# A change to a kernel

A Trainium2 kernel in raw Bass. Each change is traced through the code before it is run; then its result is given, and at the end why.

## The inputs

From the reference program:

~~~python
kernel_name = 'mk_dlrm_tower_d1_rec_r8_a5f555'
~~~

The reference program's inputs, by name, type and shape:

~~~text
dense_ctx: float32 [2048, 16]
ids: int32 [2048, 32]
tbl_0: float32 [1000, 64]
tbl_1: float32 [125000, 64]
tbl_2: float32 [1250, 64]
tbl_3: float32 [12500, 64]
tbl_4: float32 [12500, 64]
tbl_5: float32 [1250, 64]
tbl_6: float32 [1000, 64]
tbl_7: float32 [1000, 64]
tbl_8: float32 [12500, 64]
tbl_9: float32 [12500, 64]
tbl_10: float32 [125000, 64]
tbl_11: float32 [12500, 64]
tbl_12: float32 [125000, 64]
tbl_13: float32 [12500, 64]
tbl_14: float32 [1250, 64]
tbl_15: float32 [1000, 64]
tbl_16: float32 [1250, 64]
tbl_17: float32 [1250, 64]
tbl_18: float32 [12500, 64]
tbl_19: float32 [1000, 64]
tbl_20: float32 [12500, 64]
tbl_21: float32 [1000, 64]
tbl_22: float32 [1000, 64]
tbl_23: float32 [1000, 64]
tbl_24: float32 [1000, 64]
tbl_25: float32 [1000, 64]
tbl_26: float32 [1250, 64]
tbl_27: float32 [1250, 64]
tbl_28: float32 [1000, 64]
tbl_29: float32 [1000, 64]
tbl_30: float32 [1000, 64]
tbl_31: float32 [1000, 64]
W_top1: float32 [544, 512]
b_top1: float32 [512]
W_top2: float32 [512, 256]
b_top2: float32 [256]
W_top3: float32 [256, 1]
L0_rec_kernels: float32 [496, 64, 64]
~~~

## The kernel

This version passes the check below.

~~~python
import concourse.bass as bass
from concourse import mybir
from contextlib import ExitStack
P = 128
BATCH, FIELDS, DIM = 2048, 32, 64
DENSE = 16
N1, N2 = 512, 256
COUPLES = FIELDS // 2
TILE = 512
TILES = BATCH // TILE
ROWSETS = TILE // P
GATHER_SLOTS = 4
Y_SLOTS = 3
PROD_SLOTS = 4
QUADS = 4
STACK_SLOTS = 4
UNITS_PER_CHUNK = 64
RAW_CHUNKS = 16
RAW_SLOTS = 4
def interaction_units():
    units = []
    for i in range(FIELDS - 2, -1, -1):
        couples = list(range((i + 1) // 2 if i % 2 else i // 2, COUPLES))
        if i % 2 == 0:
            couples.reverse()
        units += [(i, m) for m in couples]
    for j in range(0, len(units), 2):
        if units[j][1] > units[j + 1][1]:
            units[j], units[j + 1] = units[j + 1], units[j]
    return units
def single(unit):
    return unit[0] == 2 * unit[1]
UNITS = interaction_units()
PAIRS = FIELDS * (FIELDS - 1) // 2
BLOCKS = 2 * len(UNITS)
CHUNKS = len(UNITS) // UNITS_PER_CHUNK
RAW_BLOCKS = BLOCKS // RAW_CHUNKS
def plan():
    ends = {UNITS[u][0]: u // 2 for u in range(len(UNITS))}
    for u, (i, _) in enumerate(UNITS):
        ends[i] = max(ends[i], u // 2)
    begins_last = min(u for u, (i, _) in enumerate(UNITS) if i == 0) // 2
    order = [("field", FIELDS - 1 - STACK_SLOTS)]
    group = 0
    for j in range(len(UNITS) // 2):
        if j == begins_last:
            order.append(("fields",))
        order.append(("product", j))
        order += [("field", i - STACK_SLOTS) for i in range(FIELDS - 2, STACK_SLOTS - 1, -1) if ends[i] == j]
        if j % 2 == 1 and j >= 3:
            order.append(("sum", group))
            group += 1
        for n in range(3):
            if j == begins_last + 1 + 2 * n:
                order.append(("next", FIELDS - 1 - n))
    order.append(("sum", group))
    order.append(("next", FIELDS - STACK_SLOTS))
    return order, begins_last
ORDER, FIELDS_AT = plan()
N_PROD = len(UNITS) // 2
N_GROUPS = N_PROD // 2
GROUPS_PER_CHUNK = UNITS_PER_CHUNK // QUADS
N_Y = N_PROD + 1
assert N_Y % Y_SLOTS == 0 and N_PROD % PROD_SLOTS == 0 and ORDER.count(("sum", N_GROUPS - 1)) == 1
def y_at(j):
    return j + (j >= FIELDS_AT)
def last_use(m):
    return max(u // 2 for u, (_, c) in enumerate(UNITS) if c == m)
def split_places():
    at, done = [], -1
    for what in ORDER:
        if what[0] == "product":
            done = what[1]
        elif what[0] in ("field", "next"):
            at.append([what, done])
    places = {}
    for n, (what, done) in enumerate(at):
        latest = at[n + 1][1] if n + 1 < len(at) else N_PROD - 1
        if what[0] == "field":
            latest = min(latest, min(u for u, (i, _) in enumerate(UNITS) if i == what[1]) // 2 - 1)
        places.setdefault(min(done + 1, max(latest, done)), []).append(what)
    return places
SPLITS = split_places()
def z_row(u):
    c, r = divmod(u, UNITS_PER_CHUNK)
    s, q = divmod(r, QUADS)
    return c, 32 * q + 2 * s
def field_row(f):
    s, q = divmod(f // 2, QUADS)
    return 32 * q + 2 * s + f % 2
DENSE_ROW = 2 * (COUPLES // QUADS)
EVACS = [*range(CHUNKS - 1), CHUNKS, CHUNKS - 1]
N_EVACS = len(EVACS)
J1, J2 = N1 // P, N2 // P
MLP_STEPS = [(layer, b, j) for layer, n in ((1, J1), (2, J2), (3, 1)) for b in range(2) for j in range(n)]
MLP = len(MLP_STEPS)
MLP_PASSES = TILES // 2
def mlp_at(layer, b, j):
    return MLP_STEPS.index((layer, b, j))
def tower_program(nc, dense_t, ids, tables, pair_k, w1, b1, w2, b2, w3, sums, out):
    f32, f32r, i32 = mybir.dt.float32, mybir.dt.float32r, mybir.dt.int32
    ACT = mybir.ActivationFunctionType
    ALU = mybir.AluOpType
    with ExitStack() as ctx:
        def sb(name, shape, dt):
            return ctx.enter_context(nc.sbuf_tensor(name, shape, dt))
        def bank(name, shape):
            return ctx.enter_context(nc.psum_tensor(name, shape, f32))
        def sem(name):
            return ctx.enter_context(nc.semaphore(name))
        k_split = sb("k_split", [P, BLOCKS, DIM], f32r)
        x_hi = sb("x_hi", [P, STACK_SLOTS, TILE], f32r)
        x_lo = sb("x_lo", [P, STACK_SLOTS, TILE], f32r)
        xt = sb("xt", [P, COUPLES, TILE], f32)
        prod = sb("prod", [P, PROD_SLOTS, 2 * TILE], f32)
        rows = sb("rows", [P, GATHER_SLOTS, ROWSETS, 2, DIM], f32)
        twice = sb("twice", [P, 2, ROWSETS, 2, DIM], f32)
        sums_sb = sb("sums_sb", [P, TILE], f32)
        ids_now = sb("ids_now", [P, ROWSETS * FIELDS], i32)
        ones_strip = sb("ones_strip", [P, 62], f32)
        ident = sb("ident", [P, P], f32)
        b1_sb = sb("b1_sb", [P, J1], f32)
        b2_sb = sb("b2_sb", [P, J2], f32)
        w3_sb = sb("w3_sb", [P, J2], f32)
        xt_flat = xt[:, :, :].rearrange("p m b -> p (m b)")
        raw_cols = RAW_BLOCKS * DIM
        raw = [xt_flat[0:DIM, r * raw_cols:(r + 1) * raw_cols].rearrange("p (k e) -> p k e", e=DIM)
               for r in range(RAW_SLOTS)]
        prod_flat = prod[:, :, :].rearrange("p s b -> p (s b)").rearrange("p (s b) -> p s b", b=TILE)
        rows_flat = rows[:, :, :, :, :].rearrange("p s c h d -> p (s c h d)").rearrange(
            "p (s b) -> p s b", b=TILE)
        w1_sb = xt[:, COUPLES - CHUNKS - 1:COUPLES, :]
        w2_sb = twice[:, :, :, :, :].rearrange("p h c a d -> p (h c a d)").rearrange("p (k n) -> p k n", k=J1)
        h_in_first = COUPLES - 2 * (CHUNKS + 1)
        h_in = [xt[:, h_in_first:h_in_first + CHUNKS + 1, :], prod_flat[:, 0:CHUNKS + 1, :]]
        h1 = [xt[:, J2:J2 + J1, :], rows_flat]
        h2 = [xt[:, 0:J2, :], prod_flat[:, CHUNKS + 1:CHUNKS + 1 + J2, :]]
        y_sb = [prod_flat[0:1, CHUNKS + 1 + J2, :], sums_sb[0:1, :]]
        y_banks = [bank(f"y{i}", [P, 2, TILE]) for i in range(Y_SLOTS)]
        acc = bank("acc", [P, TILE])
        x_bank = bank("x_bank", [P, TILE])
        mlp_bank = [y_banks[b // 2][:, b % 2, :] for b in range(2 * Y_SLOTS)] + [acc[:], x_bank[:]]
        ids_loaded = sem("ids_loaded")
        ident_zeroed = sem("ident_zeroed")
        strip_zeroed = sem("strip_zeroed")
        consts_made = sem("consts_made")
        raw_loaded = [sem(f"raw_loaded{r}") for r in range(RAW_SLOTS)]
        k_high = sem("k_high")
        k_ready = sem("k_ready")
        pool_passed = sem("pool_passed")
        gathered = [sem(f"gathered{s}") for s in range(GATHER_SLOTS)]
        doubled = sem("doubled")
        transposed = sem("transposed")
        x_copied = sem("x_copied")
        x_split = sem("x_split")
        y_full = sem("y_full")
        y_free = sem("y_free")
        summed = sem("summed")
        acc_read = sem("acc_read")
        stored = sem("stored")
        small_loaded = sem("small_loaded")
        weights_loaded = sem("weights_loaded")
        h_loaded = [sem(f"h_loaded{b}") for b in range(2)]
        mlp_done = sem("mlp_done")
        mlp_read = sem("mlp_read")
        out_stored = [sem(f"out_stored{b}") for b in range(2)]
        block = ctx.enter_context(nc.Block())
        def before(t, n):
            return (t + 1) * n
        ROWS_IN = COUPLES // GATHER_SLOTS * ROWSETS * 2 * 16
        def nth(f):
            return FIELDS - 1 - f
        @block.gpsimd
        def _(pool):
            pool.memset(ident[:], 0.0).then_inc(ident_zeroed, 1)
            pool.wait_ge(ident_zeroed, 1)
            pool.affine_select(out=ident[:], in_=ident[:], compare_op=ALU.not_equal, fill=1.0, base=0,
                               pattern=[[-1, P]], channel_multiplier=1).then_inc(consts_made, 1)
            with pool.Fori(0, TILES) as t:
                pool.dma_start(ids_now[:], ids[:, bass.ds(t, 1), :].rearrange("p o n -> p (o n)")
                               ).then_inc(ids_loaded, 16)
                pool.wait_ge(ids_loaded, 16 * (t + 1))
                pool.sem_inc(pool_passed, 1)
                for k in range(COUPLES):
                    m, s = COUPLES - 1 - k, k % GATHER_SLOTS
                    pool.wait_ge(doubled, before(t, FIELDS) + 2 * (k - GATHER_SLOTS) + 2)
                    pool.sem_inc(pool_passed, 1)
                    for h in (1, 0):
                        for c in range(ROWSETS):
                            f = 2 * m + h
                            pool.indirect_dma_start(
                                out=rows[:, s, c, h, :], out_offset=None, in_=tables[f],
                                in_offset=bass.IndirectOffsetOnAxis(
                                    ap=ids_now[:, c * FIELDS + f:c * FIELDS + f + 1], axis=0)
                            ).then_inc(gathered[s], 16)
                for s in range(GATHER_SLOTS):
                    pool.wait_ge(gathered[s], before(t, ROWS_IN))
                    pool.sem_inc(pool_passed, 1)
        @block.sync
        def _(sp):
            for r in range(RAW_CHUNKS):
                if r >= RAW_SLOTS:
                    sp.wait_ge(k_ready, r - RAW_SLOTS + 1)
                sp.dma_start(raw[r % RAW_SLOTS],
                             pair_k[:, r * raw_cols:(r + 1) * raw_cols].rearrange("p (k e) -> p k e", e=DIM)
                             ).then_inc(raw_loaded[r % RAW_SLOTS], 16)
            sp.dma_start(b1_sb[:], b1).then_inc(small_loaded, 16)
            sp.dma_start(b2_sb[:], b2).then_inc(small_loaded, 16)
            sp.dma_start(w3_sb[:], w3).then_inc(small_loaded, 16)
            def store_sums(t, n):
                if EVACS[n] == CHUNKS:
                    sp.wait_ge(y_free, before(t, N_Y) + FIELDS_AT + 1)
                else:
                    sp.wait_ge(acc_read, before(t, CHUNKS) + EVACS[n] + 1)
                sp.dma_start(sums[EVACS[n], :, bass.ds(t * TILE, TILE)], sums_sb[:]).then_inc(stored, 16)
            with sp.Fori(0, TILES - 1) as t:
                for n in range(N_EVACS):
                    store_sums(t, n)
            t = TILES - 1
            for n in range(N_EVACS - 1):
                store_sums(t, n)
            sp.wait_ge(transposed, TILES * FIELDS)
            sp.dma_start(w2_sb, w2).then_inc(weights_loaded, 16)
            sp.wait_ge(y_free, before(t, N_Y) + y_at(last_use(COUPLES - CHUNKS - 1)) + 1)
            sp.dma_start(w1_sb, w1).then_inc(weights_loaded, 16)
            def load_h(n, b):
                cols = bass.ds(n * TILE, TILE)
                lo, hi = DENSE_ROW, DENSE_ROW + DENSE
                sp.dma_start(h_in[b][:, 0:CHUNKS, :], sums[0:CHUNKS, :, cols].rearrange("c p b -> p c b")
                             ).then_inc(h_loaded[b], 16)
                sp.dma_start(h_in[b][0:lo, CHUNKS, :], sums[CHUNKS, 0:lo, cols]).then_inc(h_loaded[b], 16)
                sp.dma_start(h_in[b][lo:hi, CHUNKS, :], dense_t[:, cols]).then_inc(h_loaded[b], 16)
                sp.dma_start(h_in[b][hi:P, CHUNKS, :], sums[CHUNKS, hi:P, cols]).then_inc(h_loaded[b], 16)
            sp.wait_ge(y_free, before(t, N_Y) + y_at(last_use(h_in_first)) + 1)
            sp.wait_ge(stored, 16 * (N_EVACS + 1))
            load_h(0, 0)
            store_sums(t, N_EVACS - 1)
            sp.wait_ge(summed, before(t, N_GROUPS) + N_GROUPS)
            sp.wait_ge(stored, 16 * (TILES * N_EVACS + 1))
            load_h(1, 1)
            with sp.Fori(1, MLP_PASSES) as i:
                for b in range(2):
                    sp.wait_ge(mlp_done, i * MLP + mlp_at(1, b, J1 - 1) + 1)
                    load_h(2 * i + b, b)
        @block.scalar
        def _(act):
            act.sem_inc(acc_read, CHUNKS)
            act.sem_inc(stored, 16)
            act.sem_inc(doubled, FIELDS)
            act.sem_inc(mlp_read, MLP)
            for b in range(2):
                act.sem_inc(out_stored[b], 16)
            def double(t, f):
                k, s = nth(f) // 2, nth(f) // 2 % GATHER_SLOTS
                act.wait_ge(gathered[s], ROWS_IN * t + (k // GATHER_SLOTS + 1) * (ROWSETS * 32))
                nc.scalar.copy(twice[:, f % 2, :, :, :],
                               rows[:, s, :, f % 2:f % 2 + 1, :].to_broadcast([P, ROWSETS, 2, DIM])
                               ).then_inc(doubled, 1)
            def copy_field(t, f):
                act.wait_ge(transposed, FIELDS * t + nth(f) + 1)
                nc.scalar.copy(x_hi[:, f % STACK_SLOTS, :], x_bank[:]).then_inc(x_copied, 1)
                act.wait_ge(y_free, before(t, N_Y) - N_Y + y_at(last_use(f // 2)) + 1)
                part = slice(DIM * (f % 2), DIM * (f % 2) + DIM)
                nc.scalar.copy(xt[part, f // 2, :], x_bank[part, :]).then_inc(x_copied, 1)
            for r in range(RAW_CHUNKS):
                act.wait_ge(raw_loaded[r % RAW_SLOTS], 16 * (r // RAW_SLOTS + 1))
                nc.scalar.copy(k_split[0:DIM, r * RAW_BLOCKS:(r + 1) * RAW_BLOCKS, :], raw[r % RAW_SLOTS]
                               ).then_inc(k_high, 1)
            double(0, FIELDS - 1)
            double(0, FIELDS - 2)
            act.wait_ge(k_ready, RAW_CHUNKS)
            for f in range(FIELDS - 1, FIELDS - 1 - STACK_SLOTS, -1):
                copy_field(0, f)
                double(0, f - 2)
            with act.Fori(0, TILES) as t:
                for what in ORDER:
                    if what[0] == "field":
                        f = what[1]
                        copy_field(t, f)
                        if f >= 2:
                            double(t, f - 2)
                        else:
                            with act.If(t < TILES - 1):
                                double(t + 1, f - 2 + FIELDS)
                    elif what[0] == "next":
                        with act.If(t < TILES - 1):
                            copy_field(t + 1, what[1])
                            double(t + 1, what[1] - 2)
                    elif what[0] == "sum" and what[1] % GROUPS_PER_CHUNK == GROUPS_PER_CHUNK - 1:
                        act.wait_ge(summed, before(t, N_GROUPS) + what[1] + 1)
                        n = EVACS.index(what[1] // GROUPS_PER_CHUNK)
                        act.wait_ge(stored, 16 * (t * N_EVACS + n + 1))
                        nc.scalar.copy(sums_sb[:], acc[:]).then_inc(acc_read, 1)
            act.wait_ge(y_free, before(TILES - 1, N_Y) + N_Y)
            act.wait_ge(summed, before(TILES - 1, N_GROUPS) + N_GROUPS)
            act.wait_ge(stored, 16 * (TILES * N_EVACS + 1))
            act.wait_ge(small_loaded, 48)
            with act.Fori(0, MLP_PASSES) as i:
                for n, (layer, b, j) in enumerate(MLP_STEPS):
                    act.wait_ge(mlp_done, before(i, MLP) + n + 1)
                    src = mlp_bank[n % 8]
                    if layer == 1:
                        nc.scalar.activation(h1[b][:, j, :], src, ACT.Relu, bias=b1_sb[:, j:j + 1]
                                             ).then_inc(mlp_read, 1)
                    elif layer == 2:
                        nc.scalar.activation(h2[b][:, j, :], src, ACT.Relu, bias=b2_sb[:, j:j + 1]
                                             ).then_inc(mlp_read, 1)
                    else:
                        act.wait_ge(out_stored[b], 16 * (i + 1))
                        nc.scalar.copy(y_sb[b], src[0:1, :]).then_inc(mlp_read, 1)
                        act.wait_ge(mlp_read, before(i, MLP) + n + 1)
                        act.dma_start(out[0:1, bass.ds((2 * i + b) * TILE, TILE)], y_sb[b]
                                      ).then_inc(out_stored[b], 16)
            for b in range(2):
                act.wait_ge(out_stored[b], 16 * (MLP_PASSES + 1))
        @block.vector
        def _(dve):
            dve.memset(ones_strip[:], 0.0).then_inc(strip_zeroed, 1)
            dve.wait_ge(strip_zeroed, 1)
            dve.memset(ones_strip[0:DIM, 30:31], 1.0).then_inc(consts_made, 1)
            dve.memset(ones_strip[DIM:P, 31:32], 1.0).then_inc(consts_made, 1)
            dve.sem_inc(y_free, N_Y)
            for r in range(RAW_CHUNKS):
                blocks = slice(r * RAW_BLOCKS, (r + 1) * RAW_BLOCKS)
                dve.wait_ge(k_high, r + 1)
                nc.vector.tensor_tensor(k_split[DIM:P, blocks, :], raw[r % RAW_SLOTS],
                                        k_split[0:DIM, blocks, :], ALU.subtract).then_inc(k_ready, 1)
            def split_field(t, f):
                dve.wait_ge(x_copied, 2 * (FIELDS * t + nth(f)) + 2)
                nc.vector.tensor_tensor(x_lo[:, f % STACK_SLOTS, :], x_bank[:],
                                        x_hi[:, f % STACK_SLOTS, :], ALU.subtract).then_inc(x_split, 1)
            for f in range(FIELDS - 1, FIELDS - 1 - STACK_SLOTS, -1):
                split_field(0, f)
            with dve.Fori(0, TILES) as t:
                for j in range(N_PROD):
                    if j == FIELDS_AT:
                        dve.wait_ge(y_full, before(t, N_Y) + FIELDS_AT + 1)
                        dve.wait_ge(stored, 16 * (t * N_EVACS + CHUNKS))
                        nc.vector.tensor_copy(sums_sb[:], y_banks[FIELDS_AT % Y_SLOTS][:, 0, :]
                                              ).then_inc(y_free, 1)
                    dve.wait_ge(y_full, before(t, N_Y) + y_at(j) + 1)
                    dve.wait_ge(summed, before(t, N_GROUPS) + (j - PROD_SLOTS) // 2 + 1)
                    m0, m1 = UNITS[2 * j][1], UNITS[2 * j + 1][1]
                    x = xt[:, m0:m0 + 2, :] if m1 > m0 else xt[:, m0:m0 + 1, :].to_broadcast([P, 2, TILE])
                    nc.vector.tensor_tensor(prod[:, j % PROD_SLOTS, :].rearrange("p (a b) -> p a b", a=2),
                                            y_banks[y_at(j) % Y_SLOTS][:, :, :], x, ALU.mult
                                            ).then_inc(y_free, 1)
                    for kind, f in SPLITS.get(j, ()):
                        if kind == "field":
                            split_field(t, f)
                        else:
                            with dve.If(t < TILES - 1):
                                split_field(t + 1, f)
        @block.tensor
        def _(pe):
            pe.sem_inc(y_full, N_Y)
            pe.sem_inc(summed, N_GROUPS)
            pe.sem_inc(mlp_done, MLP)
            pe.wait_ge(consts_made, 3)
            def transpose_field(t, f):
                pe.wait_ge(doubled, before(t, FIELDS) + nth(f) + 1)
                if not (isinstance(t, int) and t == 0 and f == FIELDS - 1):
                    pe.wait_ge(x_split, FIELDS * t + nth(f))
                for c in range(ROWSETS):
                    last = nc.tensor.transpose(x_bank[:, P * c:P * c + P],
                                               twice[:, f % 2, c, :, :].rearrange("p a d -> p (a d)"), ident[:])
                last.then_inc(transposed, 1)
            def multiply_units(t, j, fresh):
                y = y_banks[y_at(j) % Y_SLOTS]
                pe.wait_ge(y_free, before(t, N_Y) + y_at(j) - Y_SLOTS + 1)
                for a in range(2):
                    u = 2 * j + a
                    i = UNITS[u][0]
                    if i in fresh:
                        fresh.discard(i)
                        pe.wait_ge(x_split, FIELDS * t + nth(i) + 1)
                    if 2 * u % RAW_BLOCKS == 0:
                        pe.wait_ge(k_ready, 2 * u // RAW_BLOCKS + 1)
                    k_unit = k_split[:, 2 * u:2 * u + 2, :].rearrange("p a e -> p (a e)")
                    for x, first in ((x_hi, True), (x_lo, False)):
                        last = nc.tensor.matmul(y[:, a, :], k_unit, x[:, i % STACK_SLOTS, :],
                                                start=first, stop=not first)
                last.then_inc(y_full, 1)
            def sum_group(t, g):
                c, s = divmod(g, GROUPS_PER_CHUNK)
                if s == 0:
                    pe.wait_ge(acc_read, before(t, CHUNKS) + c)
                pe.wait_ge(y_free, before(t, N_Y) + y_at(2 * g + 1) + 1)
                for q in range(QUADS):
                    last = nc.tensor.matmul(
                        acc[32 * q:32 * q + 32, :], ones_strip[:, 30 - 2 * s:62 - 2 * s],
                        prod[:, (2 * g + q // 2) % PROD_SLOTS, (q % 2) * TILE:(q % 2 + 1) * TILE],
                        start=s == 0, stop=s == GROUPS_PER_CHUNK - 1)
                last.then_inc(summed, 1)
            def sum_fields(t):
                pe.wait_ge(x_split, FIELDS * t + nth(0) + 1)
                pe.wait_ge(y_free, before(t, N_Y) + FIELDS_AT - Y_SLOTS + 1)
                for s in range(COUPLES // QUADS):
                    for q in range(QUADS):
                        last = nc.tensor.matmul(y_banks[FIELDS_AT % Y_SLOTS][32 * q:32 * q + 32, 0, :],
                                                ones_strip[:, 30 - 2 * s:62 - 2 * s],
                                                xt[:, QUADS * s + q, :],
                                                start=s == 0, stop=s == COUPLES // QUADS - 1)
                last.then_inc(y_full, 1)
            for f in range(FIELDS - 1, FIELDS - 1 - STACK_SLOTS, -1):
                transpose_field(0, f)
            with pe.Fori(0, TILES) as t:
                fresh = set(range(FIELDS - 1))
                for what in ORDER:
                    if what[0] == "field":
                        transpose_field(t, what[1])
                    elif what[0] == "next":
                        with pe.If(t < TILES - 1):
                            transpose_field(t + 1, what[1])
                    elif what[0] == "product":
                        multiply_units(t, what[1], fresh)
                    elif what[0] == "sum":
                        sum_group(t, what[1])
                    else:
                        sum_fields(t)
            pe.wait_ge(y_free, before(TILES - 1, N_Y) + N_Y)
            pe.wait_ge(weights_loaded, 32)
            pe.wait_ge(small_loaded, 48)
            with pe.Fori(0, MLP_PASSES) as i:
                for n, (layer, b, j) in enumerate(MLP_STEPS):
                    if layer == 1 and j == 0:
                        pe.wait_ge(h_loaded[b], 64 * (i + 1))
                    elif layer == 2 and j == 0:
                        pe.wait_ge(mlp_read, before(i, MLP) + mlp_at(1, b, J1 - 1) + 1)
                    elif layer == 3:
                        pe.wait_ge(mlp_read, before(i, MLP) + mlp_at(2, b, J2 - 1) + 1)
                    if n == 6:
                        pe.wait_ge(acc_read, before(TILES - 1, CHUNKS) + CHUNKS)
                    held = n - 8 if n >= 8 else max(x for x in range(MLP) if x % 8 == n) - MLP
                    pe.wait_ge(mlp_read, before(i, MLP) + held + 1)
                    w, x, k = ((w1_sb, h_in, CHUNKS + 1), (w2_sb, h1, J1), (None, h2, J2))[layer - 1]
                    dst = mlp_bank[n % 8] if layer < 3 else mlp_bank[n % 8][0:1, :]
                    for c in range(k):
                        lhs = w3_sb[:, c:c + 1] if layer == 3 else w[:, c, j * P:(j + 1) * P]
                        last = nc.tensor.matmul(dst, lhs, x[b][:, c, :], start=c == 0, stop=c == k - 1)
                    last.then_inc(mlp_done, 1)
def kernel(**inputs):
    import numpy as np
    import concourse.bacc as bacc
    from concourse.bass_utils import run_bass_kernel_spmd
    f32 = mybir.dt.float32
    nc = bacc.Bacc("TRN2", target_bir_lowering=False, num_devices=1)
    arrays = {}
    def dram_in(name, a):
        a = np.ascontiguousarray(a)
        arrays[name] = a
        return nc.dram_tensor(name, a.shape, mybir.dt.from_np(a.dtype), kind="ExternalInput").ap()
    ids = np.asarray(inputs["ids"]).reshape(TILES, ROWSETS, P, FIELDS).transpose(2, 0, 1, 3)
    ids = ids.reshape(P, TILES, ROWSETS * FIELDS)
    index = {}
    for i in range(FIELDS):
        for j in range(i + 1, FIELDS):
            index[(i, j)] = len(index)
    pair_k = np.asarray(inputs["L0_rec_kernels"])
    k = np.zeros((DIM, BLOCKS, DIM), pair_k.dtype)
    w_top1 = np.asarray(inputs["W_top1"])
    w1 = np.zeros((CHUNKS + 1, P, N1), w_top1.dtype)
    for u, (i, m) in enumerate(UNITS):
        c, row = z_row(u)
        for h in ((1,) if single((i, m)) else (0, 1)):
            k[:, 2 * u + h] = pair_k[index[(i, 2 * m + h)]]
            w1[c, row + h] = w_top1[FIELDS + index[(i, 2 * m + h)]]
    for f in range(FIELDS):
        w1[CHUNKS, field_row(f)] = w_top1[f]
    w1[CHUNKS, DENSE_ROW:DENSE_ROW + DENSE] = w_top1[FIELDS + PAIRS:]
    args = [
        dram_in("dense_t", np.asarray(inputs["dense_ctx"]).T),
        dram_in("ids", ids),
        [dram_in(f"tbl_{f}", np.asarray(inputs[f"tbl_{f}"])) for f in range(FIELDS)],
        dram_in("pair_k", k.reshape(DIM, BLOCKS * DIM)),
        dram_in("w1", w1.transpose(1, 0, 2)),
        dram_in("b1", np.asarray(inputs["b_top1"]).reshape(J1, P).T),
        dram_in("w2", np.asarray(inputs["W_top2"]).reshape(J1, P, N2).transpose(1, 0, 2)),
        dram_in("b2", np.asarray(inputs["b_top2"]).reshape(J2, P).T),
        dram_in("w3", np.asarray(inputs["W_top3"]).reshape(J2, P).T),
        nc.dram_tensor("sums", (CHUNKS + 1, P, BATCH), f32).ap(),
        nc.dram_tensor("out", (1, BATCH), f32, kind="ExternalOutput").ap(),
    ]
    tower_program(nc, *args)
    r = run_bass_kernel_spmd(nc, [arrays], core_ids=[0])
    return r.results[0]["out"].reshape(BATCH, 1)
~~~

## The check

Each version is built for the chip and then run in the instruction-level simulator with its race detector on. The run must end, and the outputs must be finite and agree with the reference within bounds. A version can fail by a data race, a semaphore race, a deadlock, NaN or inf, wrong values, a read of memory that it has not written, or a refusal by the build. The simulator fills memory that was never written with NaN and refuses most reads of bytes that still belong to an earlier tile. The race detector takes semaphore waits and drains, with what follows from them, as order. Queue order serves between TensorE's matmuls and transposes, except in the row-tile case below; on another engine it does not order a compute instruction's write after an earlier compute instruction's read, whatever the distance. It also counts as data races, when nothing orders them, two engines on one PSUM bank and 32-partition quadrant, reads included; two matmuls from different row tiles of one tiling mode into one bank and quadrant; and two Pool instructions in which different Q7 cores both read or both write the same 16 partitions, the cores being counted from each operand's start partition. A wait on an engine's compute instruction covers its earlier compute instructions. Most reads of SBUF or PSUM bytes last written under another tensor's name are refused, padding included.

## Change 1, to the kernel above

~~~diff
--- before.py
+++ after.py
@@ -1,6 +1,6 @@
 import concourse.bass as bass
 from concourse import mybir
-from contextlib import ExitStack
+from contextlib import ExitStack, nullcontext
 P = 128
 BATCH, FIELDS, DIM = 2048, 32, 64
 DENSE = 16
@@ -10,7 +10,8 @@
 TILES = BATCH // TILE
 ROWSETS = TILE // P
 GATHER_SLOTS = 4
-Y_SLOTS = 3
+Y_SLOTS = 2
+X_BANKS = 3
 PROD_SLOTS = 4
 QUADS = 4
 STACK_SLOTS = 4
@@ -35,52 +36,53 @@
 BLOCKS = 2 * len(UNITS)
 CHUNKS = len(UNITS) // UNITS_PER_CHUNK
 RAW_BLOCKS = BLOCKS // RAW_CHUNKS
+def last_product(wanted):
+    return max(u // 2 for u, unit in enumerate(UNITS) if wanted(*unit))
+def last_of_step(i):
+    return last_product(lambda a, _: a == i)
+def last_of_couple(m):
+    return last_product(lambda _, b: b == m)
+def first_of_step(i):
+    return min(u for u, unit in enumerate(UNITS) if unit[0] == i) // 2
+N_PROD = len(UNITS) // 2
+N_GROUPS = N_PROD // 2
+GROUPS_PER_CHUNK = UNITS_PER_CHUNK // QUADS
+FIELDS_AT = first_of_step(0)
+AHEAD = 6
+assert N_PROD % Y_SLOTS == 0 and N_PROD % PROD_SLOTS == 0 and (FIELDS + 1) % X_BANKS == 0
 def plan():
-    ends = {UNITS[u][0]: u // 2 for u in range(len(UNITS))}
-    for u, (i, _) in enumerate(UNITS):
-        ends[i] = max(ends[i], u // 2)
-    begins_last = min(u for u, (i, _) in enumerate(UNITS) if i == 0) // 2
-    order = [("field", FIELDS - 1 - STACK_SLOTS)]
+    lows = {0: [FIELDS - STACK_SLOTS, FIELDS - STACK_SLOTS - 1]}
+    order = [("high", FIELDS - STACK_SLOTS), ("high", FIELDS - STACK_SLOTS - 1)]
     group = 0
-    for j in range(len(UNITS) // 2):
-        if j == begins_last:
+    for j in range(N_PROD):
+        if j == FIELDS_AT:
             order.append(("fields",))
         order.append(("product", j))
-        order += [("field", i - STACK_SLOTS) for i in range(FIELDS - 2, STACK_SLOTS - 1, -1) if ends[i] == j]
+        if j == FIELDS_AT + 1:
+            order.append(("read fields",))
+        order += [("low", f) for f in lows.pop(j, ())]
+        for i in range(FIELDS - 2, 0, -1):
+            if last_of_step(i) == j:
+                f = i - STACK_SLOTS
+                if f >= 0:
+                    order.append(("high", f))
+                    lows.setdefault(max(j, min(j + 1, first_of_step(f) - 1)), []).append(f)
+                if 0 <= f - 1 < FIELDS - AHEAD:
+                    order.append(("transpose", f - 1))
         if j % 2 == 1 and j >= 3:
             order.append(("sum", group))
             group += 1
-        for n in range(3):
-            if j == begins_last + 1 + 2 * n:
-                order.append(("next", FIELDS - 1 - n))
+        for n, step in enumerate((1, 2, 3, 4, 6)):
+            if j == FIELDS_AT + step:
+                order.append(("transpose", 2 * FIELDS - 1 - n))
+                if n < STACK_SLOTS - 1:
+                    order.append(("high", 2 * FIELDS - 1 - n))
+                    lows.setdefault(j + 1, []).append(2 * FIELDS - 1 - n)
     order.append(("sum", group))
-    order.append(("next", FIELDS - STACK_SLOTS))
-    return order, begins_last
-ORDER, FIELDS_AT = plan()
-N_PROD = len(UNITS) // 2
-N_GROUPS = N_PROD // 2
-GROUPS_PER_CHUNK = UNITS_PER_CHUNK // QUADS
-N_Y = N_PROD + 1
-assert N_Y % Y_SLOTS == 0 and N_PROD % PROD_SLOTS == 0 and ORDER.count(("sum", N_GROUPS - 1)) == 1
-def y_at(j):
-    return j + (j >= FIELDS_AT)
-def last_use(m):
-    return max(u // 2 for u, (_, c) in enumerate(UNITS) if c == m)
-def split_places():
-    at, done = [], -1
-    for what in ORDER:
-        if what[0] == "product":
-            done = what[1]
-        elif what[0] in ("field", "next"):
-            at.append([what, done])
-    places = {}
-    for n, (what, done) in enumerate(at):
-        latest = at[n + 1][1] if n + 1 < len(at) else N_PROD - 1
-        if what[0] == "field":
-            latest = min(latest, min(u for u, (i, _) in enumerate(UNITS) if i == what[1]) // 2 - 1)
-        places.setdefault(min(done + 1, max(latest, done)), []).append(what)
-    return places
-SPLITS = split_places()
+    order.append(("transpose", 2 * FIELDS - AHEAD))
+    assert not lows
+    return order
+ORDER = plan()
 def z_row(u):
     c, r = divmod(u, UNITS_PER_CHUNK)
     s, q = divmod(r, QUADS)
@@ -138,8 +140,9 @@
         y_sb = [prod_flat[0:1, CHUNKS + 1 + J2, :], sums_sb[0:1, :]]
         y_banks = [bank(f"y{i}", [P, 2, TILE]) for i in range(Y_SLOTS)]
         acc = bank("acc", [P, TILE])
-        x_bank = bank("x_bank", [P, TILE])
-        mlp_bank = [y_banks[b // 2][:, b % 2, :] for b in range(2 * Y_SLOTS)] + [acc[:], x_bank[:]]
+        x_banks = [bank(f"x{i}", [P, TILE]) for i in range(X_BANKS)]
+        mlp_bank = [y_banks[b // 2][:, b % 2, :] for b in range(2 * Y_SLOTS)] + \
+            [x[:] for x in x_banks] + [acc[:]]
         ids_loaded = sem("ids_loaded")
         ident_zeroed = sem("ident_zeroed")
         strip_zeroed = sem("strip_zeroed")
@@ -151,11 +154,13 @@
         gathered = [sem(f"gathered{s}") for s in range(GATHER_SLOTS)]
         doubled = sem("doubled")
         transposed = sem("transposed")
-        x_copied = sem("x_copied")
-        x_split = sem("x_split")
+        xt_copied = sem("xt_copied")
+        high_made = sem("high_made")
+        x_free = sem("x_free")
         y_full = sem("y_full")
         y_free = sem("y_free")
         summed = sem("summed")
+        fields_summed = sem("fields_summed")
         acc_read = sem("acc_read")
         stored = sem("stored")
         small_loaded = sem("small_loaded")
@@ -170,6 +175,11 @@
         ROWS_IN = COUPLES // GATHER_SLOTS * ROWSETS * 2 * 16
         def nth(f):
             return FIELDS - 1 - f
+        X_USES = FIELDS + 1
+        def in_tile(t, f):
+            return (t, f) if f < FIELDS else (t + 1, f - FIELDS)
+        def guard(engine, t, f):
+            return engine.If(t < TILES - 1) if f >= FIELDS else nullcontext()
         @block.gpsimd
         def _(pool):
             pool.memset(ident[:], 0.0).then_inc(ident_zeroed, 1)
@@ -209,7 +219,7 @@
             sp.dma_start(w3_sb[:], w3).then_inc(small_loaded, 16)
             def store_sums(t, n):
                 if EVACS[n] == CHUNKS:
-                    sp.wait_ge(y_free, before(t, N_Y) + FIELDS_AT + 1)
+                    sp.wait_ge(x_free, X_USES * (t + 1))
                 else:
                     sp.wait_ge(acc_read, before(t, CHUNKS) + EVACS[n] + 1)
                 sp.dma_start(sums[EVACS[n], :, bass.ds(t * TILE, TILE)], sums_sb[:]).then_inc(stored, 16)
@@ -221,7 +231,7 @@
                 store_sums(t, n)
             sp.wait_ge(transposed, TILES * FIELDS)
             sp.dma_start(w2_sb, w2).then_inc(weights_loaded, 16)
-            sp.wait_ge(y_free, before(t, N_Y) + y_at(last_use(COUPLES - CHUNKS - 1)) + 1)
+            sp.wait_ge(y_free, before(t, N_PROD) + last_of_couple(COUPLES - CHUNKS - 1) + 1)
             sp.dma_start(w1_sb, w1).then_inc(weights_loaded, 16)
             def load_h(n, b):
                 cols = bass.ds(n * TILE, TILE)
@@ -231,7 +241,7 @@
                 sp.dma_start(h_in[b][0:lo, CHUNKS, :], sums[CHUNKS, 0:lo, cols]).then_inc(h_loaded[b], 16)
                 sp.dma_start(h_in[b][lo:hi, CHUNKS, :], dense_t[:, cols]).then_inc(h_loaded[b], 16)
                 sp.dma_start(h_in[b][hi:P, CHUNKS, :], sums[CHUNKS, hi:P, cols]).then_inc(h_loaded[b], 16)
-            sp.wait_ge(y_free, before(t, N_Y) + y_at(last_use(h_in_first)) + 1)
+            sp.wait_ge(y_free, before(t, N_PROD) + last_of_couple(h_in_first) + 1)
             sp.wait_ge(stored, 16 * (N_EVACS + 1))
             load_h(0, 0)
             store_sums(t, N_EVACS - 1)
@@ -258,10 +268,19 @@
                                ).then_inc(doubled, 1)
             def copy_field(t, f):
                 act.wait_ge(transposed, FIELDS * t + nth(f) + 1)
-                nc.scalar.copy(x_hi[:, f % STACK_SLOTS, :], x_bank[:]).then_inc(x_copied, 1)
-                act.wait_ge(y_free, before(t, N_Y) - N_Y + y_at(last_use(f // 2)) + 1)
+                act.wait_ge(y_free, before(t, N_PROD) - N_PROD + last_of_couple(f // 2) + 1)
                 part = slice(DIM * (f % 2), DIM * (f % 2) + DIM)
-                nc.scalar.copy(xt[part, f // 2, :], x_bank[part, :]).then_inc(x_copied, 1)
+                nc.scalar.copy(xt[part, f // 2, :], x_banks[nth(f) % X_BANKS][part, :]).then_inc(xt_copied, 1)
+            def make_high(t, f):
+                if f == FIELDS - 1 - STACK_SLOTS:
+                    act.wait_ge(x_free, X_USES * t + 1)
+                elif f < FIELDS - STACK_SLOTS:
+                    act.wait_ge(y_full, before(t, N_PROD) + last_of_step(f + STACK_SLOTS) + 1)
+                else:
+                    act.wait_ge(y_full, before(t, N_PROD) - N_PROD
+                                + last_of_step(f + STACK_SLOTS - FIELDS) + 1)
+                nc.scalar.copy(x_hi[:, f % STACK_SLOTS, :], x_banks[nth(f) % X_BANKS][:]
+                               ).then_inc(high_made, 1)
             for r in range(RAW_CHUNKS):
                 act.wait_ge(raw_loaded[r % RAW_SLOTS], 16 * (r // RAW_SLOTS + 1))
                 nc.scalar.copy(k_split[0:DIM, r * RAW_BLOCKS:(r + 1) * RAW_BLOCKS, :], raw[r % RAW_SLOTS]
@@ -269,29 +288,28 @@
             double(0, FIELDS - 1)
             double(0, FIELDS - 2)
             act.wait_ge(k_ready, RAW_CHUNKS)
-            for f in range(FIELDS - 1, FIELDS - 1 - STACK_SLOTS, -1):
+            for f in range(FIELDS - 1, FIELDS - 1 - AHEAD, -1):
                 copy_field(0, f)
                 double(0, f - 2)
+                if f > FIELDS - STACK_SLOTS:
+                    make_high(0, f)
             with act.Fori(0, TILES) as t:
                 for what in ORDER:
-                    if what[0] == "field":
+                    if what[0] == "transpose":
                         f = what[1]
-                        copy_field(t, f)
-                        if f >= 2:
-                            double(t, f - 2)
-                        else:
-                            with act.If(t < TILES - 1):
-                                double(t + 1, f - 2 + FIELDS)
-                    elif what[0] == "next":
-                        with act.If(t < TILES - 1):
-                            copy_field(t + 1, what[1])
-                            double(t + 1, what[1] - 2)
+                        with guard(act, t, f):
+                            copy_field(*in_tile(t, f))
+                        with guard(act, t, f if f >= 2 else FIELDS):
+                            double(*in_tile(t, f - 2 if f >= 2 else f - 2 + FIELDS))
+                    elif what[0] == "high":
+                        with guard(act, t, what[1]):
+                            make_high(*in_tile(t, what[1]))
                     elif what[0] == "sum" and what[1] % GROUPS_PER_CHUNK == GROUPS_PER_CHUNK - 1:
                         act.wait_ge(summed, before(t, N_GROUPS) + what[1] + 1)
                         n = EVACS.index(what[1] // GROUPS_PER_CHUNK)
                         act.wait_ge(stored, 16 * (t * N_EVACS + n + 1))
                         nc.scalar.copy(sums_sb[:], acc[:]).then_inc(acc_read, 1)
-            act.wait_ge(y_free, before(TILES - 1, N_Y) + N_Y)
+            act.wait_ge(y_free, before(TILES - 1, N_PROD) + N_PROD)
             act.wait_ge(summed, before(TILES - 1, N_GROUPS) + N_GROUPS)
             act.wait_ge(stored, 16 * (TILES * N_EVACS + 1))
             act.wait_ge(small_loaded, 48)
@@ -319,61 +337,62 @@
             dve.wait_ge(strip_zeroed, 1)
             dve.memset(ones_strip[0:DIM, 30:31], 1.0).then_inc(consts_made, 1)
             dve.memset(ones_strip[DIM:P, 31:32], 1.0).then_inc(consts_made, 1)
-            dve.sem_inc(y_free, N_Y)
+            dve.sem_inc(y_free, N_PROD)
             for r in range(RAW_CHUNKS):
                 blocks = slice(r * RAW_BLOCKS, (r + 1) * RAW_BLOCKS)
                 dve.wait_ge(k_high, r + 1)
                 nc.vector.tensor_tensor(k_split[DIM:P, blocks, :], raw[r % RAW_SLOTS],
                                         k_split[0:DIM, blocks, :], ALU.subtract).then_inc(k_ready, 1)
-            def split_field(t, f):
-                dve.wait_ge(x_copied, 2 * (FIELDS * t + nth(f)) + 2)
-                nc.vector.tensor_tensor(x_lo[:, f % STACK_SLOTS, :], x_bank[:],
-                                        x_hi[:, f % STACK_SLOTS, :], ALU.subtract).then_inc(x_split, 1)
-            for f in range(FIELDS - 1, FIELDS - 1 - STACK_SLOTS, -1):
-                split_field(0, f)
+            def make_low(t, f):
+                x = x_banks[nth(f) % X_BANKS]
+                dve.wait_ge(xt_copied, FIELDS * t + nth(f) + 1)
+                dve.wait_ge(high_made, FIELDS * t + nth(f) + 1)
+                nc.vector.tensor_tensor(x_lo[:, f % STACK_SLOTS, :], x[:], x_hi[:, f % STACK_SLOTS, :],
+                                        ALU.subtract).then_inc(x_free, 1)
+            def multiply(t, j):
+                dve.wait_ge(y_full, before(t, N_PROD) + j + 1)
+                dve.wait_ge(summed, before(t, N_GROUPS) + (j - PROD_SLOTS) // 2 + 1)
+                m0, m1 = UNITS[2 * j][1], UNITS[2 * j + 1][1]
+                x = xt[:, m0:m0 + 2, :] if m1 > m0 else xt[:, m0:m0 + 1, :].to_broadcast([P, 2, TILE])
+                nc.vector.tensor_tensor(prod[:, j % PROD_SLOTS, :].rearrange("p (a b) -> p a b", a=2),
+                                        y_banks[j % Y_SLOTS][:, :, :], x, ALU.mult).then_inc(y_free, 1)
+            def read_fields(t):
+                dve.wait_ge(fields_summed, t + 1)
+                dve.wait_ge(stored, 16 * (t * N_EVACS + CHUNKS))
+                nc.vector.tensor_copy(sums_sb[:], x_banks[FIELDS % X_BANKS][:]).then_inc(x_free, 1)
+            for f in range(FIELDS - 1, FIELDS - STACK_SLOTS, -1):
+                make_low(0, f)
             with dve.Fori(0, TILES) as t:
-                for j in range(N_PROD):
-                    if j == FIELDS_AT:
-                        dve.wait_ge(y_full, before(t, N_Y) + FIELDS_AT + 1)
-                        dve.wait_ge(stored, 16 * (t * N_EVACS + CHUNKS))
-                        nc.vector.tensor_copy(sums_sb[:], y_banks[FIELDS_AT % Y_SLOTS][:, 0, :]
-                                              ).then_inc(y_free, 1)
-                    dve.wait_ge(y_full, before(t, N_Y) + y_at(j) + 1)
-                    dve.wait_ge(summed, before(t, N_GROUPS) + (j - PROD_SLOTS) // 2 + 1)
-                    m0, m1 = UNITS[2 * j][1], UNITS[2 * j + 1][1]
-                    x = xt[:, m0:m0 + 2, :] if m1 > m0 else xt[:, m0:m0 + 1, :].to_broadcast([P, 2, TILE])
-                    nc.vector.tensor_tensor(prod[:, j % PROD_SLOTS, :].rearrange("p (a b) -> p a b", a=2),
-                                            y_banks[y_at(j) % Y_SLOTS][:, :, :], x, ALU.mult
-                                            ).then_inc(y_free, 1)
-                    for kind, f in SPLITS.get(j, ()):
-                        if kind == "field":
-                            split_field(t, f)
-                        else:
-                            with dve.If(t < TILES - 1):
-                                split_field(t + 1, f)
+                for what in ORDER:
+                    if what[0] == "product":
+                        multiply(t, what[1])
+                    elif what[0] == "read fields":
+                        read_fields(t)
+                    elif what[0] == "low":
+                        with guard(dve, t, what[1]):
+                            make_low(*in_tile(t, what[1]))
         @block.tensor
         def _(pe):
-            pe.sem_inc(y_full, N_Y)
+            pe.sem_inc(y_full, N_PROD)
             pe.sem_inc(summed, N_GROUPS)
             pe.sem_inc(mlp_done, MLP)
             pe.wait_ge(consts_made, 3)
             def transpose_field(t, f):
                 pe.wait_ge(doubled, before(t, FIELDS) + nth(f) + 1)
-                if not (isinstance(t, int) and t == 0 and f == FIELDS - 1):
-                    pe.wait_ge(x_split, FIELDS * t + nth(f))
+                if not isinstance(t, int) or nth(f) >= X_BANKS:
+                    pe.wait_ge(x_free, X_USES * t + nth(f) - X_BANKS + 1)
                 for c in range(ROWSETS):
-                    last = nc.tensor.transpose(x_bank[:, P * c:P * c + P],
+                    last = nc.tensor.transpose(x_banks[nth(f) % X_BANKS][:, P * c:P * c + P],
                                                twice[:, f % 2, c, :, :].rearrange("p a d -> p (a d)"), ident[:])
                 last.then_inc(transposed, 1)
-            def multiply_units(t, j, fresh):
-                y = y_banks[y_at(j) % Y_SLOTS]
-                pe.wait_ge(y_free, before(t, N_Y) + y_at(j) - Y_SLOTS + 1)
+            def multiply_units(t, j):
+                y = y_banks[j % Y_SLOTS]
+                pe.wait_ge(y_free, before(t, N_PROD) + j - Y_SLOTS + 1)
                 for a in range(2):
                     u = 2 * j + a
                     i = UNITS[u][0]
-                    if i in fresh:
-                        fresh.discard(i)
-                        pe.wait_ge(x_split, FIELDS * t + nth(i) + 1)
+                    if j == first_of_step(i):
+                        pe.wait_ge(x_free, X_USES * t + nth(i) + 1)
                     if 2 * u % RAW_BLOCKS == 0:
                         pe.wait_ge(k_ready, 2 * u // RAW_BLOCKS + 1)
                     k_unit = k_split[:, 2 * u:2 * u + 2, :].rearrange("p a e -> p (a e)")
@@ -385,7 +404,7 @@
                 c, s = divmod(g, GROUPS_PER_CHUNK)
                 if s == 0:
                     pe.wait_ge(acc_read, before(t, CHUNKS) + c)
-                pe.wait_ge(y_free, before(t, N_Y) + y_at(2 * g + 1) + 1)
+                pe.wait_ge(y_free, before(t, N_PROD) + 2 * g + 2)
                 for q in range(QUADS):
                     last = nc.tensor.matmul(
                         acc[32 * q:32 * q + 32, :], ones_strip[:, 30 - 2 * s:62 - 2 * s],
@@ -393,32 +412,28 @@
                         start=s == 0, stop=s == GROUPS_PER_CHUNK - 1)
                 last.then_inc(summed, 1)
             def sum_fields(t):
-                pe.wait_ge(x_split, FIELDS * t + nth(0) + 1)
-                pe.wait_ge(y_free, before(t, N_Y) + FIELDS_AT - Y_SLOTS + 1)
+                pe.wait_ge(x_free, X_USES * t + nth(0) + 1)
                 for s in range(COUPLES // QUADS):
                     for q in range(QUADS):
-                        last = nc.tensor.matmul(y_banks[FIELDS_AT % Y_SLOTS][32 * q:32 * q + 32, 0, :],
+                        last = nc.tensor.matmul(x_banks[FIELDS % X_BANKS][32 * q:32 * q + 32, :],
                                                 ones_strip[:, 30 - 2 * s:62 - 2 * s],
                                                 xt[:, QUADS * s + q, :],
                                                 start=s == 0, stop=s == COUPLES // QUADS - 1)
-                last.then_inc(y_full, 1)
-            for f in range(FIELDS - 1, FIELDS - 1 - STACK_SLOTS, -1):
+                last.then_inc(fields_summed, 1)
+            for f in range(FIELDS - 1, FIELDS - 1 - AHEAD, -1):
                 transpose_field(0, f)
             with pe.Fori(0, TILES) as t:
-                fresh = set(range(FIELDS - 1))
                 for what in ORDER:
-                    if what[0] == "field":
-                        transpose_field(t, what[1])
-                    elif what[0] == "next":
-                        with pe.If(t < TILES - 1):
-                            transpose_field(t + 1, what[1])
+                    if what[0] == "transpose":
+                        with guard(pe, t, what[1]):
+                            transpose_field(*in_tile(t, what[1]))
                     elif what[0] == "product":
-                        multiply_units(t, what[1], fresh)
+                        multiply_units(t, what[1])
                     elif what[0] == "sum":
                         sum_group(t, what[1])
-                    else:
+                    elif what[0] == "fields":
                         sum_fields(t)
-            pe.wait_ge(y_free, before(TILES - 1, N_Y) + N_Y)
+            pe.wait_ge(y_free, before(TILES - 1, N_PROD) + N_PROD)
             pe.wait_ge(weights_loaded, 32)
             pe.wait_ge(small_loaded, 48)
             with pe.Fori(0, MLP_PASSES) as i:
@@ -429,7 +444,7 @@
                         pe.wait_ge(mlp_read, before(i, MLP) + mlp_at(1, b, J1 - 1) + 1)
                     elif layer == 3:
                         pe.wait_ge(mlp_read, before(i, MLP) + mlp_at(2, b, J2 - 1) + 1)
-                    if n == 6:
+                    if n == 7:
                         pe.wait_ge(acc_read, before(TILES - 1, CHUNKS) + CHUNKS)
                     held = n - 8 if n >= 8 else max(x for x in range(MLP) if x % 8 == n) - MLP
                     pe.wait_ge(mlp_read, before(i, MLP) + held + 1)
~~~

### Trace

1. The hunks, in order.
- The import adds `nullcontext`. Constants: `Y_SLOTS` goes from 3 to 2, `X_BANKS = 3` and `AHEAD = 6` are new.
- `plan()` emits "transpose", "high", "low", "fields" and "read fields"; `SPLITS`, `y_at` and `last_use` go.
- PSUM: `y_banks` (2 tensors of two banks), `acc`, `x_banks` (3). `mlp_bank` is re-listed.
- Semaphores: `x_copied` and `x_split` become `xt_copied`, `high_made`, `x_free`; `fields_summed` is new. Helpers `in_tile` and `guard` are new.
- sync: store and load waits move to `x_free` and the new `y_free` counts.
- scalar: `copy_field` is cut in two, with `make_high`; the loop over `ORDER` routes `double` through `in_tile`.
- vector: `make_low`, `multiply`, `read_fields`.
- tensor: `transpose_field`, `multiply_units`, `sum_group`, `sum_fields`, MLP wait at `n == 7`.

2. PSUM space. Two y tensors at 2 banks each are 4, plus 1 for `acc` and 3 for x, which is 8. The Trainium skill's PSUM page gives 8 banks of 2 KiB per partition, so it fits exactly. `mlp_bank` has 4 + 3 + 1 = 8 entries, with `acc` at index 7, matching `n == 7`.

3. The schedule. Step i has 16 - ceil(i/2) units: step 30 is u0, 29 is u1, 28 is u2-3, 27 is u4-5, 26 is u6-8, and step 0 is u240-255. Hence N_PROD = 128 and FIELDS_AT = 120. `ORDER` opens with high 28 and high 27. After product 0 come lows 28 and 27, then high 26, transpose 25, high 25, transpose 24. Transposes run down to 0 (i = 5). Next-tile entries are 63, 62, 61, 60, 59 after products 121, 122, 123, 124, 126, and 58 at the end.

4. Can the x bank ring hang? The prologue transposes 31..26; nth 3, 4, 5 wait `x_free` >= 1, 2, 3, which the three prologue lows supply. In tile 0, transpose 25 (nth 6) waits 4 and transpose 24 waits 5; lows 28 and 27 after `multiply` 0 supply them. Transpose 23 after product 1 waits 6, from low 26 after `multiply` 1. At the tail, transpose 63 waits 33t+31, 62 waits 33t+32, and 61 waits 33t+33, which is `read_fields` after product 121. Entries 60, 59 and 58 wait for next-tile lows placed at 122, 123 and 124. No cycle appears.

5. Do the x_hi and x_lo slots hold? `make_high` 28 waits `y_full` >= 128t + 127 + 1, the whole previous tile, whose step 0 used slot 0. High 27 reuses slot 3 of field 31, which no matmul reads; its wait `X_USES * t + 1` covers `make_low` 31. `make_low` waits `high_made` and so inherits the matmul readers' order. This closes.

6. Does `sum_fields` lose its order against the next `copy_field`? The wait for couple 15 is for `multiply` 120. That waited `y_full` of product 120, which PE issued after `sum_fields`; the Trainium skill's TensorE page states matmuls complete in program order. The result in bank 32 % 3 = 2 is read under `fields_summed`, and nth 29 previously held that bank, freed before count 33t+32. `sums_sb` waits `stored` >= 16*(5t+4), meaning the chunk 2 store. Closed.

7. The scalar loop's `double`. The old text was `double(t + 1, f - 2 + FIELDS)` for f < 2. The new one is `double(*in_tile(t, f - 2 if f >= 2 else f - 2 + FIELDS))`, with `return (t, f) if f < FIELDS else (t + 1, f - FIELDS)`.
Trip f = 25 gives in_tile(t, 23) = (t, 23), right. Trip f = 63 gives in_tile(t, 61) = (t+1, 29), right.
Trip f = 1 gives 1 - 2 + 32 = 31. As 31 < 32, the pair is (t, 31), not (t+1, 31). Trip f = 0 likewise gives (t, 30). Is the tile number harmless there?

8. `double(t, 31)` has k = 0, s = 0 and waits `gathered[0]` >= `ROWS_IN * t + 128`, where ROWS_IN = 4*4*2*16 = 512. For t = 0 that is 128. Tile 1's first gathers into slot 0 finish at 512 + 128 = 640. The value 128 was waited for in the prologue, so the wait holds nothing back. The instruction reads `rows[:, 0, :, 1]`, bytes that Pool's tile 1, k = 0 gathers write.

9. Does another line order them? Pool's tile 1, k = 0 waits `doubled` >= 64 - 6 = 58, i.e. 26 doubles of tile 0, through nth 25. The extra copy is the 33rd double, so Pool does not wait for it before writing. On the scalar side, tile 0's last slot 0 wait is k = 12, at 512, before the tile 1 gathers. The intervening waits are on `transposed`, `y_free`, `y_full`, `x_free`, `summed` and `stored`; none descends from tile 1 gathers. `pool_passed` is never awaited. PE's transpose of tile 1 field 31 waits `doubled` >= 65, which this unsynchronised copy supplies. The DMA writes and the ScalarE read stay unordered.

10. The guards do not hide it: `guard(act, t, FIELDS)` runs the body for t = 0, 1, 2, so f = 1 and f = 0 both execute it. Should the gathers happen to land early, values would be right, yet the ordering is still missing.

11. Remaining places. `store_sums` on `x_free` >= 33(t+1) names `read_fields` exactly, as it precedes next-tile lows on VectorE. The MLP's x banks were last read by `read_fields` at product 121 and by earlier `make_low` calls, covered by the final `y_free` wait. `w2_sb` waits every transpose. These close.

12. Forecast: the unordered gather into `rows` slot 0 against the scalar copy for fields 31 and 30 of the next tile is present on every schedule, at the end of tile 0. Stale values are only possible, and depend on gather timing. The race detector should report a data race first.

Verdict before the run: it fails with a data race (chance of passing: 4 in 100).

### Result

The version failed with a data race.

~~~text
RaceCondition: Single-core race (core 0)
READ(rows) without proper synchronization with prior op WRITE(rows) that updates gathered0 to 528, but this READ only waited on gathered0 >= 512. The prior op is SDMA packets on SWDGE queue 0 (qPoolDynamic) engines 0,1,2,3,4,5,6,7,8,9,10,11,12,13,14,15 (#130 on engine 0).
Prior Instruction I-81 :  PL DMACopy out=[dt.float32@rows_set+64:[[2048, 128], [1, 64]]] in=[dt.float32@tbl_31_set:[[64, 1000], [1, 64]], dt.int32@ids_now_set+31:[[128, 128], [1, 1]], R[Pool_last_index_79]] queue=qPoolDynamic mode=Copy oob_is_err=True cce_op=AluOpType.bypass single_packet=False ant_dge_precooked=False  update:S[gathered0]+=16
Current Instruction I-1078 : ACT TensorCopy wait:S[gathered0]>=R[Activation_tmp_1075] out=[dt.float32@twice_set+512:[[1024, 128], [1, 512]]] in=[dt.float32@rows_set+64:[[2048, 128], [128, 4], [0, 2], [1, 64]]]  update:S[doubled]++1
~~~

## Trying a fix

Step 7 found this: for f = 1, `in_tile(t, 31)` keeps tile t. The read of `rows_set+64` into `twice_set+512` is that copy; `gathered0` 512 is tile 0's total, and 528 the next tile's first gather. The repair must pass `t + 1` when f < 2.

~~~diff
--- before.py
+++ after.py
@@ -301,5 +301,5 @@
                             copy_field(*in_tile(t, f))
                         with guard(act, t, f if f >= 2 else FIELDS):
-                            double(*in_tile(t, f - 2 if f >= 2 else f - 2 + FIELDS))
+                            double(*(in_tile(t, f - 2) if f >= 2 else (t + 1, f - 2 + FIELDS)))
                     elif what[0] == "high":
                         with guard(act, t, what[1]):
~~~

For f = 1 and f = 0 the copies now wait for 512 * (t + 1) + 128 on `gathered[0]`, which covers the next tile's first gathers. Pool needs only 26 doubles of tile t to issue them, so no cycle forms, and the guard skips the last tile. The number of doubles stays the same. The remaining risk is a fault hidden later, in the x bank handover between tiles or in the MLP; recounting those waits shows none. Chance of passing: 90 in 100.

The patched version passed the check.

The patched line makes both wrapped copies name the next tile, and with it the race is gone; the forecast held. It does not show how a chip behaves, since the patched version was not run on one. The patch cures the fault: the extra wait is only the one that the read of fresh rows needs. It gives up no part of the change, and no other caller of `in_tile` needs mending, since the others pass the field unreduced.

## Why change 1 failed

The deciding rule, on the Trainium skill's DMA page, is that a DMA's data counts as landed only at its full semaphore increment, so a reader has to be ordered after a count that includes the gathers it reads, here by ScalarE's own wait on `gathered`. Before the change, the explicit `double(t + 1, f - 2 + FIELDS)` supplied that count. A chip is exposed too: a late gather would leave fields 7 and 6 of the old tile in slot 0.

The trace in hindsight. The trace's forecast was right. Step 7 decided it by evaluating `in_tile` at 31, and steps 8 and 9 recount the semaphore targets correctly. Step 12 is false in "at the end of tile 0": transpose 1 follows `last_of_step(6)`, u168, so the copy comes after product 84 of 0 to 127, and the one for f = 0 after product 90. Step 9's list of intervening waits omits those on `gathered` slots 1 to 3, which do not order the tile 1 gathers either. It also names `x_free`, but ScalarE's only `x_free` wait, in `make_high` for field 27, comes at the start of `ORDER`, before the k = 12 wait. The bank ring and slot reuse closed in steps 4 to 6 stand unchanged in the patched version, which passed.

To carry over. When a change routes a tile and field pair through a wrapping helper such as `in_tile`, evaluate each caller at the wrap (here f = 1 and 0) and compare the resulting semaphore target with the increments of the DMA that fills the slot.
